# A change to a kernel

A Trainium2 kernel in raw Bass. Each change is traced through the code before it is run; then its result is given, and at the end why.

## The inputs

From the reference program:

~~~python
kernel_name = 'mk_adaln_d1_jaxref_r8_3658cc'
_drawn_inputs = setup_inputs
def setup_inputs(seed: int=0):
    np.random.seed(seed)
    _w = jnp.asarray
    def _L0_attn_setup():
        import jax, jax.numpy as jnp
        import numpy as np
        N_HEAD = 16
        EPS = 1e-06
        def _linear_attention(q, k, v):
            B, H, D = (q.shape[1], q.shape[2], q.shape[3])
            def step(carry, qkv_t):
                S, z = carry
                qt, kt, vt = qkv_t
                S = S + kt[..., :, None] * vt[..., None, :]
                z = z + kt
                num = jnp.einsum('bhi,bhij->bhj', qt, S)
                den = jnp.sum(qt * z, axis=-1, keepdims=True)
                return ((S, z), num / (den + EPS))
            S0 = jnp.zeros((B, H, D, D), q.dtype)
            z0 = jnp.zeros((B, H, D), q.dtype)
            _, y = jax.lax.scan(step, (S0, z0), (q, k, v))
            return y
        key = jax.random.key(seed)
        k1, k2, k3 = jax.random.split(key, 3)
        B, T, C = (2, 256, 128)
        x = jax.random.normal(k1, (B, T, C), dtype=jnp.float32)
        w_attn = jax.random.normal(k2, (C, 3 * C), dtype=jnp.float32) * 0.02
        w_proj = jax.random.normal(k3, (C, C), dtype=jnp.float32) * 0.02
        return {'x': x, 'w_attn': w_attn, 'w_proj': w_proj}
    _L0_attn_in = _L0_attn_setup()
    def _L0_ffn_setup():
        import jax, jax.numpy as jnp
        import numpy as np
        D = 128
        H = 512
        E = 8
        B, N = (2, 256)
        key = jax.random.key(seed)
        ks = jax.random.split(key, 5)
        x = jax.random.normal(ks[0], (B, N, D), dtype=jnp.float32)
        W1 = jax.random.normal(ks[1], (E, D, H), dtype=jnp.float32) / np.sqrt(D)
        W2 = jax.random.normal(ks[2], (E, H, D), dtype=jnp.float32) / np.sqrt(H)
        Wg = jax.random.normal(ks[3], (D, E), dtype=jnp.float32) / np.sqrt(D)
        bg = jax.random.normal(ks[4], (E,), dtype=jnp.float32) * 0.01
        return {'x': x, 'W1': W1, 'W2': W2, 'Wg': Wg, 'bg': bg}
    _L0_ffn_in = _L0_ffn_setup()
    _L0_c = _w((lambda *s: np.random.randn(*s).astype(np.float32) * 0.05)(2, 128))
    _L0_wmod = _w((lambda *s: np.random.randn(*s).astype(np.float32) * 0.05)(128, 6 * 128) * 128 ** (-0.5))
    _d = {'L0_attn_x': _L0_attn_in['x'], 'L0_attn_w_attn': _L0_attn_in['w_attn'], 'L0_attn_w_proj': _L0_attn_in['w_proj'], 'L0_ffn_W1': _L0_ffn_in['W1'], 'L0_ffn_W2': _L0_ffn_in['W2'], 'L0_ffn_Wg': _L0_ffn_in['Wg'], 'L0_ffn_bg': _L0_ffn_in['bg'], 'L0_c': _L0_c, 'L0_wmod': _L0_wmod}
    _x0 = _d['L0_attn_x']
    _d['L0_attn_x'] = jax.random.normal(jax.random.fold_in(jax.random.key(seed), 1), (2, 2048, 128), dtype=_x0.dtype)
    del _x0
    return _d
def setup_inputs(seed=0):
    import zlib
    import numpy as np
    out = dict(_drawn_inputs(seed))
    spreads = {}
    factors = {'L0_attn_w_attn': 8.0, 'L0_attn_w_proj': 8.0, 'L0_ffn_bg': 3.051}
    for name, (base, spread) in spreads.items():
        noise = np.random.default_rng([zlib.crc32(name.encode()), seed]).standard_normal(out[name].shape)
        drawn = base * np.exp(spread * noise) if base else spread * noise
        out[name] = jnp.asarray(drawn.astype(out[name].dtype))
    for name, factor in factors.items():
        out[name] = (out[name] * factor).astype(out[name].dtype)
    return out
~~~

## The kernel

This version passes the check below. Parts that the changes do not touch are left out, as marked.

~~~python
from contextlib import ExitStack
import concourse.bass as bass
from concourse import mybir
F32 = mybir.dt.float32
I32 = mybir.dt.int32
ALU = mybir.AluOpType
ACT = mybir.ActivationFunctionType
AX = mybir.AxisListType
B, T, C = 2, 2048, 128
HEADS, HD = 16, 8
E, HID = 8, 512
P = 128
NT = B * T // P
GT = 4
HEAD, TAIL = slice(0, 2 * GT), slice(2 * GT, NT)
FIRST, LAST = (0, 1), (2, 3)
G = NT // GT
L = 64
HC = HID // P
SLOT_TILES = NT + E - 1
EXPERT_TILES = NT + 1
# ... lines 22 to 32 stand in the diff
def wait_ge(eng, sem, value):
    if not isinstance(value, int) or value > 0:
        eng.wait_ge(sem, value)
class Count:
    def __init__(self, eng, sem, before=0):
        self.eng, self.sem, self.before, self.n = eng, sem, before, 0
    def link(self, *instructions):
        for ins in instructions:
            if ins is not None:
                self.n += 1
                ins.then_inc(self.sem, 1)
        self.eng.wait_ge(self.sem, self.before + self.n)
def build(nc, x, w_attn, w_proj, w1, w2, wg, bg, c, wmod, out):
    sorted_rows = nc.dram_tensor("sorted_rows", ((E * EXPERT_TILES + 1) * P, ROW), F32, kind="Internal").ap()
    with ExitStack() as ctx:
        def sb(name, shape, dt=F32):
            return ctx.enter_context(nc.sbuf_tensor(name, shape, dt))
        def sem(name):
            return ctx.enter_context(nc.semaphore(name))
        x_all = sb("x_all", [P, NT, C])
        row_buf = [sb(f"row_buf{n}", [P, GT, ROW]) for n in range(2)]
        w1_all = sb("w1_all", [P, E, HID])
# ... lines 55 to 62 left out
        c_col = sb("c_col", [P, B])
# ... lines 64 to 68 left out
        mod_bc = sb("mod_bc", [P, B, 4, C])
        gate_a = sb("gate_a", [P, B, 2, C])
        gate_s = sb("gate_s", [P, B, 2, C])
        ident = sb("ident", [P, P])
        ones = sb("ones", [P, P])
# ... lines 74 to 79 left out
        iota_tok = sb("iota_tok", [1, E, NT])
        iota_tile = sb("iota_tile", [1, ROUNDS * RING, E])
# ... lines 82 to 113 left out
        h2_t = sb("h2_t", [P, GT * P])
# ... lines 115 to 119 left out
        place = sb("place", [P, E, GT + 1])
# ... lines 121 to 123 left out
        region = sb("region", [1, E])
        tail_i = sb("tail_i", [1, E], I32)
        cnt = sb("cnt", [1, E])
        r_cmp = sb("r_cmp", [1, E, NT])
        tiles_e = sb("tiles_e", [1, E])
        tiles_cum = sb("tiles_cum", [1, E])
        t_cmp = sb("t_cmp", [1, ROUNDS * RING, E])
# ... lines 131 to 153 stand in the diff
            sem(n) for n in ("c_in", "wmod_in", "wqkv_in", "wproj_in", "wgate_in", "w1_in", "w2_in"))
        consts, masks = sem("consts"), sem("masks")
        c_exp_done, c_ready, cols_mm, mod_mm, quad_ready, mod_out, gate_chain, gates_ready = (
            sem(n) for n in ("c_exp_done", "c_ready", "cols_mm", "mod_mm", "quad_ready", "mod_out", "gate_chain",
                             "gates_ready"))
        var_ready, root_ready, norm_ready = sem("var_ready"), sem("root_ready"), sem("norm_ready")
        dve_chain, act_chain, pool_chain = sem("dve_chain"), sem("act_chain"), sem("pool_chain")
        xhat_ready, xt_mm, ht_ready = sem("xhat_ready"), sem("xt_mm"), sem("ht_ready")
# ... lines 162 to 164 left out
        v_ready, kn_ready, kq_ready, qz_ready, inv_ready, inv_mm, rden_ready = (
            sem(n) for n in ("v_ready", "kn_ready", "kq_ready", "qz_ready", "inv_ready", "inv_mm", "rden_ready"))
        score_mm, probs_ready = sem("score_mm"), sem("probs_ready")
        kv_mm, state_ready, y_mm, y_ready = (sem(n) for n in ("kv_mm", "state_ready", "y_mm", "y_ready"))
        proj_mm, x1_ready = sem("proj_mm"), sem("x1_ready")
        var2_ready, guess2_ready, norm2_ready, centred, plain_ready = (
            sem(n) for n in ("var2_ready", "guess2_ready", "norm2_ready", "centred", "plain_ready"))
        h2_ready, h2t_mm, h2t_ready, logit_mm, onehot_ready, rank_mm, slots_ready = (
# ... lines 173 to 186 stand in the diff
        x_v = x.rearrange("b (g s p) c -> b g p s c", s=2, p=P)
        out_rows = out.rearrange("b t c -> (b t) c")
        sorted_v = sorted_rows.rearrange("(n p) c -> n p c", p=P)
        blk = ctx.enter_context(nc.Block())
        @blk.sync
        def _(sp):
            with nc.allow_non_contiguous_dma(reason="256 values of c, by column"):
                sp.dma_start(c_col[:], c.rearrange("b c -> c b")).then_inc(c_in, 16)
            sp.dma_start(wmod_sb[:], wmod).then_inc(wmod_in, 16)
            for g in range(G):
                for b in range(B):
# ... lines 198 to 218 stand in the diff
                load(n, n % RING)
            for ring in range(RING):
                sp.wait_ge(row_out[ring], 16 * len(range(ring, SLOT_TILES, RING)))
        @blk.gpsimd
        def _(pool):
# ... lines 224 to 227 left out
            nc.gpsimd.affine_select(out=ident[:], in_=ident[:], compare_op=ALU.not_equal, fill=1.0, base=0,
                                    pattern=[[-1, P]], channel_multiplier=1).then_inc(consts, 1)
# ... lines 230 to 236 left out
            nc.gpsimd.affine_select(out=bl, in_=bl, compare_op=ALU.is_ge, fill=0.0, base=HD - 1,
                                    pattern=[[HD, HEADS], [0, HD]], channel_multiplier=-1).then_inc(masks, 1)
            chain.link(nc.gpsimd.memset(causal[:], 1.0))
            for half in range(2):
                rows = slice(L * half, L * half + L)
                nc.gpsimd.affine_select(out=causal[rows], in_=causal[rows], compare_op=ALU.is_ge, fill=0.0, base=0,
                                        pattern=[[0, QUADS], [1, L]], channel_multiplier=-1).then_inc(masks, 1)
                pool.wait_ge(masks, 2 + half)
            for n in range(2):
                nc.gpsimd.memset(v_m[n][:], 0.0).then_inc(masks, 1)
            for n in range(2):
                nc.gpsimd.memset(k_q[n][:], 0.0).then_inc(masks, 1)
# ... lines 249 to 261 stand in the diff
                           allow_small_or_imprecise_dtypes=True).then_inc(masks, 1)
            nc.gpsimd.iota(prefer[:], pattern=[[0, GT], [-1, E]], base=E, channel_multiplier=0,
                           allow_small_or_imprecise_dtypes=True).then_inc(masks, 1)
            nc.gpsimd.iota(counts[:], pattern=[[REGION, E], [0, GT + 1]], base=0, channel_multiplier=0,
# ... lines 266 to 271 stand in the diff
            gates = Count(pool, gate_chain)
            pool.wait_ge(var_ready, 2)
            nc.gpsimd.tensor_tensor(root[:, TAIL], var[:, TAIL], minus_half[:, 0:1].broadcast_to([P, NT - 2 * GT]), ALU.pow
                                    ).then_inc(root_ready, 1)
            pool.wait_ge(probs_ready, 2)
            for b in range(B):
# ... lines 278 to 282 left out
                gates.link(nc.gpsimd.tensor_tensor(g_in, gate_a[:, b], gate_s[:, b], ALU.mult))
            pool.wait_ge(wproj_in, 16)
            for b in range(B):
                last = nc.gpsimd.tensor_tensor(wproj_b[:, b], wproj[:], mod_bc[:, b, 0], ALU.mult)
# ... lines 287 to 292 stand in the diff
            def route_norm(r, par):
                ready = r + 1 if isinstance(r, int) else pool.to_reg(r + 1)
                x1, h2 = row_buf[par][:, :, C:2 * C], row_buf[par][:, :, 0:C]
                pool.wait_ge(masks, 2)
                pool.wait_ge(norm2_ready, ready)
                nc.gpsimd.tensor_tensor(h2, x1, mean2[:].unsqueeze(2).broadcast_to([P, GT, C]), ALU.subtract
                                        ).then_inc(centred, 1)
                pool.wait_ge(masks, 2)
                pool.wait_ge(centred, ready)
                nc.gpsimd.tensor_tensor(h2, h2, rstd2[:].unsqueeze(2).broadcast_to([P, GT, C]), ALU.mult
# ... lines 303 to 332 stand in the diff
                rows_out(n, n % RING)
        @blk.scalar
        def _(act):
# ... lines 336 to 401 left out
            def route_turned(r):
                act.wait_ge(h2t_mm, r + 1)
                nc.scalar.activation(h2_t[:], F0[:], ACT.Copy).then_inc(h2t_ready, 1)
# ... lines 405 to 433 left out
            with act.Fori(0, G // 2 - 2) as k:
                step(2 * k + 1, 1, Count(act, act_chain, before + 4 * k))
                step(2 * k + 2, 0, Count(act, act_chain, before + 4 * k + 2))
            chain.n = before + 2 * (G - 4)
# ... lines 438 to 469 stand in the diff
            chain = Count(dve, dve_chain)
            def spread(st, mean, diff, var, chain):
                V.tensor_tensor(diff, st[:, :, 1], st[:, :, 4], ALU.subtract)
# ... lines 473 to 540 left out
            def core_probs(g, s, b, quads=range(QUADS)):
                wait_ge(dve, y_mm, 4 * g + 2 * s - 1)
                for q in quads:
                    dve.wait_ge(score_mm, 16 * g + 8 * s + 4 * b + q + 1)
                    V.tensor_tensor(probs[:, s, b, q, :], score_bank[q % 2][:, 0:QUADS * L],
                                    causal[:].rearrange("p a t -> p (a t)"), ALU.mult).then_inc(probs_ready, 1)
            def core_state(g, u):
                dve.wait_ge(kv_mm, 4 * g + u + 1)
                V.tensor_tensor(state[:, u % 2].rearrange("p b (q h r) -> p (b q) h r", q=QUADS, h=2),
                                ST[:, 0:B * L].rearrange("p (n r) -> p n r", r=2 * HD).unsqueeze(2).broadcast_to(
                                    [P, B * QUADS, 2, 2 * HD]),
                                block_b[:].rearrange("p b (q h r) -> p (b q) h r", q=QUADS, h=2), ALU.mult
                                ).then_inc(state_ready, 1)
            def core_y(g, par, u):
# ... lines 555 to 559 left out
                V.tensor_tensor(y_n[:, s, :, L * half:L * half + L],
                                y_bank[half][:, 0:2 * L].rearrange("p (b t) -> p b t", b=B), r,
                                ALU.mult).then_inc(y_ready, 1)
            def core_x1(g, par, turn):
                if par:
                    dve.wait_ge(scattered[1], 16 * GT * turn + 16)
# ... lines 566 to 572 stand in the diff
            def route_stats(r, par, chain):
                dve.wait_ge(x1_ready, r + 2)
                for t in range(GT):
                    last = V.bn_stats(stats2[:, t, :], row_buf[par][:, t, C:2 * C])
                if not isinstance(r, int) or r:
                    dve.wait_ge(plain_ready, r)
                chain.link(last)
                spread(stats2[:], mean2[:], diff2[:], var2[:], chain).then_inc(var2_ready, 1)
            def route_newton(r, chain):
                dve.wait_ge(guess2_ready, r + 1)
                newton(rstd2[:], guess2[:], newton2[:], var2[:], chain).then_inc(norm2_ready, 1)
# ... lines 584 to 623 left out
            def rden_and_slots(f, r, par, chain, front, route):
# ... lines 625 to 632 left out
                    b = V.reciprocal(den_inv[:], den[:])
                if route:
                    a = V.tensor_tensor_scan(place[:].rearrange("p e n -> p (e n)"),
# ... lines 636 to 641 stand in the diff
                if front:
                    V.tensor_copy(qz[:].rearrange("p (n j) -> p n j", j=HD),
                                  den_inv[:].unsqueeze(2).broadcast_to([P, GT * HEADS, HD])).then_inc(inv_ready, 1)
                if route:
# ... lines 646 to 650 left out
                    V.tensor_copy(slot_i[par][:], slot_f[:]).then_inc(slots_ready, 1)
            LINKS = 3 + 3 + 1 + 7 + 7
            def step(g, par, turn, chain, front=True, route=True):
                f, fpar = g + 1, 1 - par
                n = chain.n
                core_probs(g, 0, 1, LAST)
# ... lines 657 to 674 stand in the diff
                core_y(g, par, 2)
                if front:
                    core_state(g, 4)
                    core_probs(f, 0, 0, FIRST)
                rden_and_slots(f, g - 1, 1 - par, chain, front, route)
                if front:
                    core_probs(f, 0, 0, LAST)
                core_y(g, par, 3)
# ... lines 683 to 688 stand in the diff
            front_elu_q(0, 0)
            front_elu_k(0, 0)
# ... lines 691 to 694 left out
            core_probs(0, 0, 1, FIRST)
            dve.wait_ge(root_ready, 2)
            first_rstd(TAIL)
# ... lines 698 to 781 stand in the diff
            pe.wait_ge(c_ready, 1)
            pe.wait_ge(wmod_in, 16)
# ... lines 784 to 787 left out
            mm(F2[:, 0:E], ones[0:1, :], bg_row[:], start=True, stop=True).then_inc(cols_mm, 1)
# ... lines 789 to 889 left out
            def route_turn(r, par, front=False):
                pe.wait_ge(h2_ready, r + 1)
                if front:
                    pe.wait_ge(v_ready, r + 3)
                for t in range(GT):
                    last = nc.tensor.transpose(F0[:, t * P:(t + 1) * P], row_buf[par][:, t, 0:C], ident[:])
                last.then_inc(h2t_mm, 1)
            def route_logits(r):
                pe.wait_ge(h2t_ready, r + 1)
                for t in range(GT):
                    last = mm(LOGIT[:, t * E:(t + 1) * E], h2_t[:, t * P:(t + 1) * P], wg_sb[:],
                              start=True, stop=True)
                last.then_inc(logit_mm, 1)
            def route_rank(r):
                pe.wait_ge(onehot_ready, r + 1)
                hot = onehot[:].rearrange("p n e -> p (n e)")
                mm(RANK, upper[:], hot, start=True, stop=True)
                mm(TOTAL, ones[:], hot, start=True, stop=True).then_inc(rank_mm, 1)
# ... lines 908 to 952 left out
            step(0, 0, route=False)
            with pe.Fori(0, G // 2 - 1) as k:
# ... lines 955 to 984 stand in the diff
                    if not edge or n + 2 < SLOT_TILES:
                        expert_turn(n + 2, (j + 2) % RING, k + (j + 2) // RING)
                    if not edge or n + 1 < SLOT_TILES:
# ... lines 988 to 998 stand in the diff
        'L0_wmod']
_OUTS = [((2, 2048, 128), 'float32')]
# ... lines 1001 to 1018 left out
~~~

## The check

Each version is built for the chip and then run in the instruction-level simulator with its race detector on. The run must end, and the outputs must be finite and agree with the reference within bounds. A version can fail by a data race, a semaphore race, a deadlock, NaN or inf, wrong values, a read of memory that it has not written, or a refusal by the build. The simulator fills memory that was never written with NaN and refuses most reads of bytes that still belong to an earlier tile. The race detector takes semaphore waits and drains, with what follows from them, as order. Queue order serves between TensorE's matmuls and transposes, except in the row-tile case below; on another engine it does not order a compute instruction's write after an earlier compute instruction's read, whatever the distance. It also counts as data races, when nothing orders them, two engines on one PSUM bank and 32-partition quadrant, reads included; two matmuls from different row tiles of one tiling mode into one bank and quadrant; and two Pool instructions in which different Q7 cores both read or both write the same 16 partitions, the cores being counted from each operand's start partition. A wait on an engine's compute instruction covers its earlier compute instructions. Most reads of SBUF or PSUM bytes last written under another tensor's name are refused, padding included.

## Change 1, to the kernel above

~~~diff
--- before.py
+++ after.py
@@ -22,11 +22,15 @@
 REGION = EXPERT_TILES * P
 CHUNKS = GT * P // L
 QUADS = 4
-ROW = 2 * C + 8
+ROW = 3 * C + 8
 NO_TOKEN = 8192
 RING = 6
 WBUFS = 3
 ROUNDS = -(-SLOT_TILES // RING)
+EARLY = GT * (G - 2) - (E - 1)
+OPEN = -(-EARLY // RING)
+CLOSING = 3
+TURN_AT, LOGITS_AT, RANK_AT, SCATTER_AT = 4, 5, 6, 6
 EPS = 1e-5
 DEN_EPS = 1e-6
 MOD_MIN = 0.25
@@ -131,23 +135,32 @@
         t_skip = sb("t_skip", [1, ROUNDS * RING, E])
         t_exp = sb("t_exp", [1, ROUNDS * RING])
         t_row = sb("t_row", [1, ROUNDS * RING])
+        digits = sb("digits", [1, ROUNDS * RING])
+        eights = sb("eights", [1, RING])
         code = sb("code", [1, ROUNDS])
         t_row_i = sb("t_row_i", [1, ROUNDS * RING], I32)
+        early_code = sb("early_code", [1, OPEN], I32)
         t_code = sb("t_code", [1, ROUNDS], I32)
+        full_e = sb("full_e", [1, E])
+        full_cum = sb("full_cum", [1, E])
+        done_e = sb("done_e", [1, E + 1])
+        done_step = sb("done_step", [1, E])
+        done_first = sb("done_first", [1, 1])
+        gelu_warm = sb("gelu_warm", [P, 1])
         flat_v = [v_m[n][:].rearrange("p n a c -> p (n a c)") for n in range(2)]
-        slot_row = [flat_v[0][:, n * ROW:(n + 1) * ROW] for n in range(RING)]
         gelu = [flat_v[1][:, n * HID:(n + 1) * HID].rearrange("p (k c) -> p k c", k=HC) for n in range(2)]
         flat_q = [q_m[n][:].rearrange("p a t -> p (a t)") for n in range(2)]
         y_row = [flat_q[0][:, n * C:(n + 1) * C] for n in range(RING)]
-        gb_sel, y_gated, h_col = ([flat_q[1][:, (2 * i + n) * P:(2 * i + n + 1) * P] for n in range(2)]
-                                  for i in range(3))
+        slot_row = [flat_v[0][:, n * ROW:(n + 1) * ROW] for n in range(RING - 1)] + [flat_q[0][:, RING * C:RING * C + ROW]]
+        y_gated, h_col = ([flat_q[1][:, (2 * i + n) * P:(2 * i + n + 1) * P] for n in range(2)]
+                          for i in range(2))
         w1_cur = [k_q[0][:, n, :] for n in range(WBUFS)]
         w2_cur = [k_q[1][:, n, :].rearrange("p (k c) -> p k c", k=HC) for n in range(WBUFS)]
         slot_token = [sb(f"slot_token{n}", [P, 1], I32) for n in range(RING)]
-        gb_diff = sb("gb_diff", [P, C])
         bank = [ctx.enter_context(nc.psum_tensor(f"bank{n}", [P, 512], F32)) for n in range(8)]
         F0, F1, F2, S0, S1, ST, Y0, Y1 = bank
         score_bank, y_bank = [S0, S1], [Y0, Y1]
+        turn_bank, up_bank, down_bank = [F1, F2], [S0, S1], [Y0, Y1, ST]
         LOGIT, RANK, TOTAL = (F0[:, i * GT * E:(i + 1) * GT * E] for i in range(3))
         x_in = [sem(f"x_in{g}") for g in range(G)]
         c_in, wmod_in, wqkv_in, wproj_in, wgate_in, w1_in, w2_in = (
@@ -173,14 +186,15 @@
             sem(n) for n in ("h2_ready", "h2t_mm", "h2t_ready", "logit_mm", "onehot_ready", "rank_mm",
                              "slots_ready"))
         scattered = [sem(f"scattered{n}") for n in range(2)]
-        tails_ready, table_ready, closed = sem("tails_ready"), sem("table_ready"), sem("closed")
+        early_rows, early_codes, rows_ready, codes_ready = (
+            sem(n) for n in ("early_rows", "early_codes", "rows_ready", "codes_ready"))
+        tails_ready, closed, gate_rows = sem("tails_ready"), sem("closed"), sem("gate_rows")
         row_in = [sem(f"row_in{n}") for n in range(RING)]
         row_mm, col_ready, w1c_ready, w2c_ready, up_mm, gelu_ready, down_mm, gated_ready, yrow_ready = (
             sem(n) for n in ("row_mm", "col_ready", "w1c_ready", "w2c_ready", "up_mm", "gelu_ready", "down_mm",
                              "gated_ready", "yrow_ready"))
         row_out = [sem(f"row_out{n}") for n in range(RING)]
         def close_runs(eng, queue_experts):
-            eng.wait_ge(tails_ready, 1)
             for e in queue_experts:
                 row = eng.value_load(tail_i[0:1, e:e + 1], min_val=e * REGION, max_val=e * REGION + NT * P)
                 eng.dma_start(sorted_rows[bass.ds(row, P)], zeros[:]).then_inc(closed, 16)
@@ -198,21 +212,33 @@
                     sp.dma_start(x_all[:, GT * g + 2 * b:GT * g + 2 * b + 2, :], x_v[b, g]).then_inc(x_in[g], 16)
             sp.dma_start(w1_all[:], w1.rearrange("e d h -> d e h")).then_inc(w1_in, 16)
             sp.dma_start(w2_all[:], w2.rearrange("e (k p) d -> p e k d", p=P)).then_inc(w2_in, 16)
-            close_runs(sp, range(0, E, 2))
-            sp.wait_ge(table_ready, 1)
             def load(n, ring):
                 tile = sp.value_load(t_row_i[0:1, n:n + 1] if isinstance(n, int) else t_row_i[0:1, bass.ds(n, 1)],
                                      min_val=0, max_val=E * EXPERT_TILES)
-                if isinstance(n, int) and n == 0:
-                    sp.wait_ge(closed, 16 * E)
-                    for half in range(2):
-                        sp.wait_ge(scattered[half], 16 * (NT // 2 + half))
                 wait_ge(sp, yrow_ready, n - RING + 1)
                 sp.dma_start(slot_row[ring], sorted_v[bass.ds(tile, 1)].rearrange("o p c -> p (o c)")
                              ).then_inc(row_in[ring], 16)
-            for ring in range(RING):
-                load(ring, ring)
-            with sp.Fori(1, ROUNDS - 1) as k:
+            sp.wait_ge(early_rows, 1)
+            sp.wait_ge(y_mm, 1 + 4 * (G - 1))
+            sp.wait_ge(score_mm, 16 * (G - 1))
+            for half in range(2):
+                sp.wait_ge(scattered[half], 16 * (GT * (G // 2 - 1) + half))
+            for n in range(EARLY - CLOSING - 2):
+                load(n, n % RING)
+            sp.wait_ge(tails_ready, 1)
+            close_runs(sp, range(E // 2))
+            for n in range(EARLY - CLOSING - 2, EARLY - CLOSING):
+                load(n, n % RING)
+            close_runs(sp, range(E // 2, E))
+            for n in range(EARLY - CLOSING, EARLY):
+                load(n, n % RING)
+            sp.wait_ge(rows_ready, 1)
+            sp.wait_ge(closed, 16 * E)
+            for half in range(2):
+                sp.wait_ge(scattered[half], 16 * (NT // 2 + half))
+            for n in range(EARLY, RING * OPEN):
+                load(n, n % RING)
+            with sp.Fori(OPEN, ROUNDS - 1) as k:
                 for ring in range(RING):
                     load(RING * k + ring, ring)
             for n in range(RING * (ROUNDS - 1), SLOT_TILES):
@@ -249,13 +275,11 @@
             for n in range(2):
                 nc.gpsimd.memset(k_n[n][:], 0.0).then_inc(masks, 1)
             for n in range(2):
-                chain.link(nc.gpsimd.memset(row_buf[n][:, :, 2 * C:ROW], 0.0))
+                chain.link(nc.gpsimd.memset(row_buf[n][:, :, 3 * C:ROW], 0.0))
                 meta = row_buf[n][:].rearrange("p (b s) r -> p b s r", b=B)
-                chain.link(nc.gpsimd.iota(meta[:, :, :, 2 * C], pattern=[[T, B], [P, 2]],
+                chain.link(nc.gpsimd.iota(meta[:, :, :, 3 * C], pattern=[[T, B], [P, 2]],
                                           base=-NO_TOKEN - n * 2 * P, channel_multiplier=1,
                                           allow_small_or_imprecise_dtypes=True))
-                chain.link(nc.gpsimd.iota(meta[:, :, :, 2 * C + 1], pattern=[[1, B], [0, 2]], base=0,
-                                          channel_multiplier=0, allow_small_or_imprecise_dtypes=True))
             nc.gpsimd.iota(iota_tok[:], pattern=[[0, E], [P, NT]], base=0, channel_multiplier=0,
                            allow_small_or_imprecise_dtypes=True).then_inc(masks, 1)
             nc.gpsimd.iota(iota_tile[:], pattern=[[1, ROUNDS * RING], [0, E]], base=0, channel_multiplier=0,
@@ -266,6 +290,9 @@
                            allow_small_or_imprecise_dtypes=True).then_inc(masks, 1)
             nc.gpsimd.iota(region[:], pattern=[[REGION, E]], base=0, channel_multiplier=0,
                            allow_small_or_imprecise_dtypes=True).then_inc(masks, 1)
+            for j in range(RING):
+                chain.link(nc.gpsimd.memset(eights[:, j:j + 1], float(E ** j)))
+            chain.link(nc.gpsimd.memset(done_e[:], 0.0))
             chain.link(nc.gpsimd.memset(minus_half[:], -0.5))
             chain.link(nc.gpsimd.memset(carry[:], 1.0))
             nc.gpsimd.memset(carry[:, :, 0:1], 0.0).then_inc(masks, 1)
@@ -287,6 +314,10 @@
             gates.link(last)
             nc.gpsimd.tensor_scalar(mod_bc[:, :, 2, :], mod_bc[:, :, 2, :], 1.0, None, ALU.add
                                     ).then_inc(gates_ready, 1)
+            for n in range(2):
+                nc.gpsimd.tensor_copy(row_buf[n][:, :, 2 * C:3 * C].rearrange("p (b s) c -> p b s c", b=B),
+                                      mod_bc[:, :, 3, :].unsqueeze(2).broadcast_to([P, B, 2, C])
+                                      ).then_inc(gate_rows, 1)
             def route_root(r):
                 pool.wait_ge(var2_ready, r + 1)
                 nc.gpsimd.tensor_tensor(guess2[:], var2[:], minus_half[:], ALU.pow).then_inc(guess2_ready, 1)
@@ -303,30 +334,35 @@
                                         ).then_inc(plain_ready, 1)
             def route_scatter(r, par):
                 there = r + 1 if isinstance(r, int) else pool.to_reg(r + 1)
-                pool.wait_ge(masks, 12)
+                pool.wait_ge(gate_rows, 2)
                 pool.wait_ge(slots_ready, there)
                 for t in range(GT):
                     pool.indirect_dma_start(sorted_rows,
                                             bass.IndirectOffsetOnAxis(ap=slot_i[par][:, t:t + 1], axis=0),
                                             row_buf[par][:, t, :], None).then_inc(scattered[par], 16)
-            def route(r, par, norm=True):
+            def route(r, par):
                 route_root(r)
-                if norm:
-                    route_norm(r, par)
+                route_norm(r, par)
                 route_scatter(r, par)
             with pool.Fori(0, G // 2 - 1) as k:
                 route(2 * k, 0)
                 route(2 * k + 1, 1)
-            route(G - 2, 0)
-            route(G - 1, 1, norm=False)
+            route_root(G - 2)
+            route_norm(G - 2, 0)
+            route_root(G - 1)
+            route_scatter(G - 2, 0)
             def rows_out(n, ring):
                 ready = n + 1 if isinstance(n, int) else pool.to_reg(n + 1)
-                pool.wait_ge(scattered[0], 16 * NT // 2)
+                pool.wait_ge(gate_rows, 2)
                 pool.wait_ge(yrow_ready, ready)
                 pool.indirect_dma_start(out_rows, bass.IndirectOffsetOnAxis(ap=slot_token[ring][:], axis=0),
                                         y_row[ring], None, bounds_check=B * T - 1, oob_is_err=False
                                         ).then_inc(row_out[ring], 16)
-            with pool.Fori(0, ROUNDS - 1) as k:
+            for n in range(RING * OPEN):
+                if n == SCATTER_AT:
+                    route_scatter(G - 1, 1)
+                rows_out(n, n % RING)
+            with pool.Fori(OPEN, ROUNDS - 1) as k:
                 for ring in range(RING):
                     rows_out(RING * k + ring, ring)
             for n in range(RING * (ROUNDS - 1), SLOT_TILES):
@@ -438,32 +474,60 @@
             step(G - 3, 1, chain)
             step(G - 2, 0, chain, norm=False)
             step(G - 1, 1, None, front=False, norm=False)
-            route_turned(G - 1)
-            close_runs(act, range(1, E, 2))
-            act.wait_ge(logit_mm, G)
-            nc.scalar.activation(h2_t[:, 0:1], c_col[:, 0:1], ACT.Gelu_apprx_tanh)
+            nc.scalar.activation(gelu_warm[:], c_col[:, 0:1], ACT.Gelu_apprx_tanh)
+            def pick_w1(n, wbuf, code, j):
+                wait_ge(act, up_mm, n - WBUFS + 1)
+                nc.scalar.activation(w1_cur[wbuf], w1_all[:, bass.ds((code >> (3 * j)) & (E - 1), 1)].rearrange(
+                    "p o h -> p (o h)"), ACT.Copy).then_inc(w1c_ready, 1)
             def column(n, par):
                 wait_ge(act, up_mm, n - 1)
                 act.wait_ge(row_mm, n + 1)
-                nc.scalar.activation(h_col[par], [F0, F1][par][:, 0:P], ACT.Copy).then_inc(col_ready, 1)
+                nc.scalar.activation(h_col[par], turn_bank[par][:, 0:P], ACT.Copy).then_inc(col_ready, 1)
             def hidden(n, par):
                 wait_ge(act, down_mm, n - 1)
                 act.wait_ge(up_mm, n + 1)
-                nc.scalar.activation(gelu[par], [S0, S1][par][:].rearrange("p (k c) -> p k c", k=HC),
+                nc.scalar.activation(gelu[par], up_bank[par][:].rearrange("p (k c) -> p k c", k=HC),
                                      ACT.Gelu_apprx_tanh).then_inc(gelu_ready, 1)
+            def load_code(codes, k):
+                return act.value_load(codes[0:1, k:k + 1] if isinstance(k, int) else codes[0:1, bass.ds(k, 1)],
+                                      min_val=0, max_val=E ** RING - 1)
+            act.wait_ge(w1_in, 16)
+            act.wait_ge(score_mm, 16 * (G - 1))
+            act.wait_ge(early_codes, 1)
+            first = [load_code(early_code, k) for k in range(OPEN)]
+            for n in range(WBUFS):
+                pick_w1(n, n, first[0], n)
+            column(0, 0)
+            column(1, 1)
+            for n in range(RING * OPEN):
+                hidden(n, n % 2)
+                column(n + 2, n % 2)
+                if n == TURN_AT + 1:
+                    route_turned(G - 1)
+                ahead = n + WBUFS
+                if ahead < EARLY:
+                    pick_w1(ahead, ahead % WBUFS, first[ahead // RING], ahead % RING)
+                else:
+                    if ahead == EARLY:
+                        act.wait_ge(codes_ready, 1)
+                    if ahead == EARLY or ahead % RING == 0:
+                        then = load_code(t_code, ahead // RING)
+                    pick_w1(ahead, ahead % WBUFS, then, ahead % RING)
             def experts(k, edge):
+                code = load_code(t_code, k)
                 for j in range(RING):
                     n = RING * k + j
-                    if edge < 1 or n < SLOT_TILES:
+                    if not edge or n < SLOT_TILES:
                         hidden(n, j % 2)
-                    if edge < 1 or n + 2 < SLOT_TILES:
+                    if not edge or n + 2 < SLOT_TILES:
                         column(n + 2, j % 2)
-            column(0, 0)
-            column(1, 1)
-            experts(0, 0)
-            with act.Fori(1, ROUNDS - 1) as k:
-                experts(k, 0)
-            experts(ROUNDS - 1, 1)
+                    if j == RING - WBUFS and not edge:
+                        code = load_code(t_code, k + 1)
+                    if not edge or n + WBUFS < SLOT_TILES:
+                        pick_w1(n + WBUFS, j % WBUFS, code, (j + WBUFS) % RING)
+            with act.Fori(OPEN, ROUNDS - 1) as k:
+                experts(k, False)
+            experts(ROUNDS - 1, True)
         @blk.vector
         def _(dve):
             V = nc.vector
@@ -566,7 +630,7 @@
                 elif not isinstance(g, int) or g:
                     dve.wait_ge(scattered[0], 16 * GT * turn)
                 if not isinstance(g, int) or g:
-                    V.tensor_scalar(row_buf[par][:, :, 2 * C], row_buf[par][:, :, 2 * C], 4.0 * P, None, ALU.add)
+                    V.tensor_scalar(row_buf[par][:, :, 3 * C], row_buf[par][:, :, 3 * C], 4.0 * P, None, ALU.add)
                 dve.wait_ge(proj_mm, g + 1)
                 V.tensor_tensor(row_buf[par][:, :, C:2 * C], x_all[:, bass.ds(GT * g, GT), :],
                                 F0[:].rearrange("p (t c) -> p t c", t=GT), ALU.add).then_inc(x1_ready, 1)
@@ -636,6 +700,8 @@
                                              carry[:].rearrange("p e n -> p (e n)"),
                                              counts[:].rearrange("p e n -> p (e n)"), 0.0, ALU.mult, ALU.add)
                 chain.link(a if route else None, b if front else None)
+                if route and isinstance(r, int) and r == G - 1:
+                    V.tensor_copy(tail_i[:], place[0:1, :, GT]).then_inc(tails_ready, 1)
                 if route:
                     a = V.tensor_tensor(pick_row[:], RANK.rearrange("p (n e) -> p n e", e=E),
                                         place[:, :, 0:GT].rearrange("p e n -> p n e"), ALU.add)
@@ -657,18 +723,24 @@
                 if route:
                     route_stats(g - 1, 1 - par, chain)
                 core_y(g, par, 0)
+                if not front:
+                    early_full(chain)
+                    core_state(g, 2)
+                    core_probs(g, 1, 0, FIRST)
                 if route:
                     route_newton(g - 1, chain)
                 if front:
                     front_elu_q(f, fpar)
                     front_elu_k(f, fpar)
-                core_state(g, 2)
-                core_probs(g, 1, 0, FIRST)
+                    core_state(g, 2)
+                    core_probs(g, 1, 0, FIRST)
                 core_probs(g, 1, 0, LAST)
                 core_y(g, par, 1)
                 if route:
                     route_modulate(g - 1, 1 - par, chain)
                 core_probs(g, 1, 1, FIRST)
+                if not front:
+                    early_table(chain)
                 core_probs(g, 1, 1, LAST)
                 core_state(g, 3)
                 z_and_argmax(f, fpar, g - 1, chain, front, route)
@@ -683,6 +755,8 @@
                 if front:
                     core_state(f, 1)
                     core_probs(f, 0, 1, FIRST)
+                else:
+                    first_w2()
                 core_x1(g, par, turn)
                 if front and route:
                     assert chain.n - n == LINKS, chain.n - n
@@ -698,84 +772,141 @@
             step(0, 0, 0, chain, route=False)
             dve.wait_ge(masks, 15)
             dve.wait_ge(gates_ready, 1)
-            V.tensor_tensor(gb_diff[:], mod_bc[:, 1, 3], mod_bc[:, 0, 3], ALU.subtract)
             before = chain.n
             with dve.Fori(0, G // 2 - 1) as k:
                 step(2 * k + 1, 1, k, Count(dve, dve_chain, before + 2 * LINKS * k))
                 step(2 * k + 2, 0, k + 1, Count(dve, dve_chain, before + 2 * LINKS * k + LINKS))
             chain.n = before + LINKS * (G - 2)
-            step(G - 1, 1, G // 2 - 1, chain, front=False)
-            route_stats(G - 1, 1, chain)
-            route_newton(G - 1, chain)
-            dve.wait_ge(norm2_ready, G)
-            route_modulate(G - 1, 1, chain, norm=True)
-            z_and_argmax(G, 0, G - 1, chain, False, True)
-            rden_and_slots(G, G - 1, 1, chain, False, True)
-            V.tensor_copy(tail_i[:], place[0:1, :, GT]).then_inc(tails_ready, 1)
-            chain.link(V.tensor_tensor(cnt[:], place[0:1, :, GT], region[:], ALU.subtract))
-            chain.link(V.tensor_tensor(r_cmp[:], cnt[:].unsqueeze(2).broadcast_to([1, E, NT]), iota_tok[:], ALU.is_gt))
-            chain.link(V.tensor_reduce(tiles_e[:], r_cmp[:], AX.X, ALU.add))
-            chain.link(V.tensor_tensor_scan(tiles_cum[:], ones[0:1, 0:1].broadcast_to([1, E]), tiles_e[:], 0.0,
-                                            ALU.mult, ALU.add))
-            V.tensor_scalar(tiles_e[:], tiles_e[:], -1.0, float(EXPERT_TILES), ALU.mult, ALU.add)
-            chain.link(V.tensor_tensor(t_cmp[:], tiles_cum[:].unsqueeze(1).broadcast_to([1, ROUNDS * RING, E]),
-                                       iota_tile[:], ALU.is_le))
-            V.tensor_reduce(t_exp[:], t_cmp[:], AX.X, ALU.add)
-            chain.link(V.tensor_tensor(t_skip[:], t_cmp[:], tiles_e[:].unsqueeze(1).broadcast_to(
-                [1, ROUNDS * RING, E]), ALU.mult))
-            V.tensor_scalar(t_exp[:], t_exp[:], float(E - 1), None, ALU.min)
-            chain.link(V.tensor_reduce(t_row[:], t_skip[:], AX.X, ALU.add))
-            chain.link(V.tensor_tensor(t_row[:], t_row[:], iota_tile[:, :, 0], ALU.add))
-            chain.link(V.tensor_scalar(t_row[:], t_row[:], float(E * EXPERT_TILES), None, ALU.min))
-            V.tensor_copy(t_row_i[:], t_row[:]).then_inc(table_ready, 1)
-            t_ring = t_exp[:].rearrange("o (n r) -> o n r", r=RING)
-            chain.link(V.scalar_tensor_tensor(out=code[:], in0=t_ring[:, :, RING - 1], scalar=float(E),
-                                              in1=t_ring[:, :, RING - 2],
-                                              op0=ALU.mult, op1=ALU.add))
-            for j in range(RING - 3, -1, -1):
-                chain.link(V.scalar_tensor_tensor(out=code[:], in0=code[:], scalar=float(E), in1=t_ring[:, :, j],
-                                                  op0=ALU.mult, op1=ALU.add))
-            chain.link(V.tensor_copy(t_code[:], code[:]))
-            dve.wait_ge(w1_in, 16)
-            dve.wait_ge(w2_in, 16)
-            def pick_w1(n, wbuf, code, j):
-                wait_ge(dve, up_mm, n - WBUFS + 1)
-                V.tensor_copy(w1_cur[wbuf], w1_all[:, bass.ds((code >> (3 * j)) & (E - 1), 1)].rearrange(
-                    "p o h -> p (o h)")).then_inc(w1c_ready, 1)
+            def early_full(chain):
+                chain.link(V.scalar_tensor_tensor(out=cnt[:], in0=place[0:1, :, GT], scalar=-float(P), in1=region[:],
+                                                  op0=ALU.add, op1=ALU.subtract))
+                chain.link(V.tensor_tensor(r_cmp[:], cnt[:].unsqueeze(2).broadcast_to([1, E, NT]), iota_tok[:],
+                                           ALU.is_ge))
+                chain.link(V.tensor_reduce(full_e[:], r_cmp[:], AX.X, ALU.add))
+                V.tensor_scalar(tiles_e[:], full_e[:], -1.0, float(EXPERT_TILES), ALU.mult, ALU.add)
+                chain.link(V.tensor_tensor_scan(full_cum[:], ones[0:1, 0:1].broadcast_to([1, E]), full_e[:], 0.0,
+                                                ALU.mult, ALU.add))
+            def early_table(chain):
+                n = OPEN * RING
+                chain.link(V.tensor_tensor(t_cmp[:, 0:n], full_cum[:].unsqueeze(1).broadcast_to([1, n, E]),
+                                           iota_tile[:, 0:n], ALU.is_le))
+                a = V.tensor_tensor(t_skip[:, 0:n], t_cmp[:, 0:n], tiles_e[:].unsqueeze(1).broadcast_to([1, n, E]),
+                                    ALU.mult)
+                chain.link(a, V.tensor_reduce(t_exp[:, 0:n], t_cmp[:, 0:n], AX.X, ALU.add))
+                a = V.tensor_reduce(t_row[:, 0:n], t_skip[:, 0:n], AX.X, ALU.add)
+                chain.link(a, V.tensor_tensor(
+                    digits[:, 0:n].rearrange("o (k r) -> o k r", r=RING),
+                    t_exp[:, 0:n].rearrange("o (k r) -> o k r", r=RING),
+                    eights[:].unsqueeze(1).broadcast_to([1, OPEN, RING]), ALU.mult))
+                V.tensor_tensor(t_row_i[:, 0:EARLY], t_row[:, 0:EARLY], iota_tile[:, 0:EARLY, 0], ALU.add
+                                ).then_inc(early_rows, 1)
+                chain.link(V.tensor_reduce(code[:, 0:OPEN], digits[:, 0:n].rearrange("o (k r) -> o k r", r=RING), AX.X,
+                                           ALU.add))
+                V.tensor_copy(early_code[:], code[:, 0:OPEN]).then_inc(early_codes, 1)
+            def early_done(chain):
+                chain.link(V.tensor_tensor(done_step[:], full_e[:], full_cum[:], ALU.subtract))
+                chain.link(V.tensor_scalar(done_step[:], done_step[:], float(EARLY), 0.0, ALU.add, ALU.max))
+                chain.link(V.tensor_tensor(done_e[:, 0:E], done_step[:], full_e[:], ALU.min))
+                V.tensor_scalar(done_first[:], done_e[:, 0:1], -float(EARLY), None, ALU.add)
+                chain.link(V.tensor_tensor(done_step[:], done_e[:, 1:E + 1], done_e[:, 0:E], ALU.subtract))
+            def late_rest(chain):
+                chain.link(V.tensor_tensor(cnt[:], place[0:1, :, GT], region[:], ALU.subtract))
+                chain.link(V.tensor_tensor(r_cmp[:], cnt[:].unsqueeze(2).broadcast_to([1, E, NT]), iota_tok[:],
+                                           ALU.is_gt))
+                chain.link(V.tensor_reduce(tiles_e[:], r_cmp[:], AX.X, ALU.add))
+                chain.link(V.tensor_tensor(tiles_e[:], tiles_e[:], done_e[:, 0:E], ALU.subtract))
+                V.scalar_tensor_tensor(out=done_step[:], in0=done_step[:], scalar=float(EXPERT_TILES), in1=tiles_e[:],
+                                       op0=ALU.add, op1=ALU.subtract)
+                chain.link(V.tensor_tensor_scan(tiles_cum[:], ones[0:1, 0:1].broadcast_to([1, E]), tiles_e[:],
+                                                float(EARLY), ALU.mult, ALU.add))
+            def late_table(chain):
+                k = OPEN - 1
+                n, rounds = slice(RING * k, RING * ROUNDS), ROUNDS - k
+                tiles = RING * rounds
+                chain.link(V.tensor_tensor(t_cmp[:, n], tiles_cum[:].unsqueeze(1).broadcast_to([1, tiles, E]),
+                                           iota_tile[:, n], ALU.is_le))
+                a = V.tensor_tensor(t_skip[:, n], t_cmp[:, n], done_step[:].unsqueeze(1).broadcast_to([1, tiles, E]),
+                                    ALU.mult)
+                chain.link(a, V.tensor_reduce(t_exp[:, n], t_cmp[:, n], AX.X, ALU.add))
+                a = V.tensor_reduce(t_row[:, n], t_skip[:, n], AX.X, ALU.add)
+                chain.link(a, V.tensor_scalar(t_exp[:, n], t_exp[:, n], float(E - 1), None, ALU.min))
+                a = V.scalar_tensor_tensor(out=t_row[:, n], in0=t_row[:, n], scalar=done_first[:], in1=iota_tile[:, n, 0],
+                                           op0=ALU.add, op1=ALU.add)
+                chain.link(a, V.tensor_tensor(
+                    digits[:, n].rearrange("o (k r) -> o k r", r=RING),
+                    t_exp[:, n].rearrange("o (k r) -> o k r", r=RING),
+                    eights[:].unsqueeze(1).broadcast_to([1, rounds, RING]), ALU.mult))
+                late = slice(EARLY, RING * ROUNDS)
+                V.tensor_scalar(t_row_i[:, late], t_row[:, late], float(E * EXPERT_TILES), None, ALU.min
+                                ).then_inc(rows_ready, 1)
+                chain.link(V.tensor_reduce(code[:, k:ROUNDS], digits[:, n].rearrange("o (k r) -> o k r", r=RING), AX.X,
+                                           ALU.add))
+                V.tensor_copy(t_code[:, k:ROUNDS], code[:, k:ROUNDS]).then_inc(codes_ready, 1)
+            def load_code(codes, k):
+                return dve.value_load(codes[0:1, k:k + 1] if isinstance(k, int) else codes[0:1, bass.ds(k, 1)],
+                                      min_val=0, max_val=E ** RING - 1)
             def pick_w2(n, wbuf, code, j):
                 wait_ge(dve, down_mm, n - WBUFS + 1)
                 V.tensor_copy(w2_cur[wbuf], w2_all[:, bass.ds((code >> (3 * j)) & (E - 1), 1)].rearrange(
                     "p o k c -> p (o k) c")).then_inc(w2c_ready, 1)
-            def finish(n, par, ring, k):
+            def finish(n, par, ring, bank, k):
                 row = slot_row[ring]
                 wait_ge(dve, row_in[ring], 16 * k + 16)
-                V.scalar_tensor_tensor(out=gb_sel[par], in0=gb_diff[:], scalar=row[:, 2 * C + 1:2 * C + 2],
-                                       in1=mod_bc[:, 0, 3], op0=ALU.mult, op1=ALU.add).then_inc(gated_ready, 1)
                 wait_ge(dve, row_out[ring], 16 * k)
-                V.tensor_scalar(slot_token[ring][:], row[:, 2 * C:2 * C + 1], float(NO_TOKEN), None, ALU.add)
+                V.tensor_scalar(slot_token[ring][:], row[:, 3 * C:3 * C + 1], float(NO_TOKEN), None, ALU.add)
                 dve.wait_ge(down_mm, n + 1)
-                dve.wait_ge(gated_ready, 2 * n + 1)
-                V.tensor_tensor(y_gated[par], [Y0, Y1][par][:, 0:C], gb_sel[par], ALU.mult
+                V.tensor_tensor(y_gated[par], down_bank[bank][:, 0:C], row[:, 2 * C:3 * C], ALU.mult
                                 ).then_inc(gated_ready, 1)
-                dve.wait_ge(gated_ready, 2 * n + 2)
+                dve.wait_ge(gated_ready, n + 1)
                 V.tensor_tensor(y_row[ring], y_gated[par], row[:, C:2 * C], ALU.add).then_inc(yrow_ready, 1)
+            first = []
+            def first_w2():
+                dve.wait_ge(w2_in, 16)
+                dve.wait_ge(early_codes, 1)
+                first.extend(load_code(early_code, k) for k in range(OPEN))
+                pick_w2(0, 0, first[0], 0)
+            def early_slot(n):
+                finish(n, n % 2, n % RING, n % WBUFS, n // RING)
+                ahead = n + WBUFS
+                if ahead < EARLY:
+                    pick_w2(ahead, ahead % WBUFS, first[ahead // RING], ahead % RING)
+            step(G - 1, 1, G // 2 - 1, chain, front=False)
+            route_stats(G - 1, 1, chain)
+            pick_w2(1, 1, first[0], 1)
+            pick_w2(2, 2, first[0], 2)
+            early_done(chain)
+            route_newton(G - 1, chain)
+            early_slot(0)
+            dve.wait_ge(norm2_ready, G)
+            route_modulate(G - 1, 1, chain, norm=True)
+            for n in range(1, LOGITS_AT):
+                early_slot(n)
+            z_and_argmax(G, 0, G - 1, chain, False, True)
+            for n in range(LOGITS_AT, RANK_AT):
+                early_slot(n)
+            rden_and_slots(G, G - 1, 1, chain, False, True)
+            early_slot(RANK_AT)
+            late_rest(chain)
+            early_slot(RANK_AT + 1)
+            late_table(chain)
+            for n in range(RANK_AT + 2, EARLY - WBUFS):
+                early_slot(n)
+            dve.wait_ge(codes_ready, 1)
+            then = load_code(t_code, OPEN - 1)
+            for n in range(EARLY - WBUFS, RING * OPEN - WBUFS):
+                early_slot(n)
+                ahead = n + WBUFS
+                pick_w2(ahead, ahead % WBUFS, then, ahead % RING)
             def experts(k, edge):
-                code = dve.value_load(t_code[0:1, bass.ds(k, 1)] if not isinstance(k, int) else t_code[0:1, k:k + 1],
-                                      min_val=0, max_val=E ** RING - 1)
+                code = load_code(t_code, k)
                 for j in range(RING):
                     n = RING * k + j
-                    there = not edge or n < SLOT_TILES
-                    if there:
-                        pick_w1(n, j % WBUFS, code, j)
+                    if not edge or n < SLOT_TILES:
                         pick_w2(n, j % WBUFS, code, j)
-                    if not isinstance(n, int) or 3 <= n < SLOT_TILES + 3:
-                        finish(n - 3, (j + 1) % 2, (j - 3) % RING, k if j >= 3 else k - 1)
-            experts(0, False)
-            with dve.Fori(1, ROUNDS - 1) as k:
+                    finish(n - 3, (j + 1) % 2, (j - 3) % RING, j % WBUFS, k if j >= 3 else k - 1)
+            with dve.Fori(OPEN, ROUNDS - 1) as k:
                 experts(k, False)
             experts(ROUNDS - 1, True)
-            for n in range(RING * ROUNDS - 3, SLOT_TILES):
-                finish(n, n % 2, n % RING, ROUNDS - 1)
         @blk.tensor
         def _(pe):
             mm = nc.tensor.matmul
@@ -955,30 +1086,40 @@
                 step(2 * k + 1, 1)
                 step(2 * k + 2, 0)
             step(G - 1, 1, front=False)
-            route_turn(G - 1, 1)
-            route_logits(G - 1)
-            route_rank(G - 1)
-            pe.wait_ge(slots_ready, G)
             def expert_turn(n, ring, k):
                 pe.wait_ge(row_in[ring], 16 * k + 16)
                 wait_ge(pe, col_ready, n - 1)
-                nc.tensor.transpose([F0, F1][ring % 2][:, 0:P], slot_row[ring][:, 0:C], ident[:]).then_inc(row_mm, 1)
+                nc.tensor.transpose(turn_bank[ring % 2][:, 0:P], slot_row[ring][:, 0:C], ident[:]).then_inc(row_mm, 1)
             def expert_up(n, par, wbuf):
                 pe.wait_ge(w1c_ready, n + 1)
                 pe.wait_ge(col_ready, n + 1)
                 wait_ge(pe, gelu_ready, n - 1)
                 for j in range(HC):
-                    last = mm([S0, S1][par][:, j * P:(j + 1) * P], w1_cur[wbuf][:, j * P:(j + 1) * P], h_col[par],
+                    last = mm(up_bank[par][:, j * P:(j + 1) * P], w1_cur[wbuf][:, j * P:(j + 1) * P], h_col[par],
                               start=True, stop=True)
                 last.then_inc(up_mm, 1)
             def expert_down(n, par, wbuf):
                 pe.wait_ge(gelu_ready, n + 1)
                 pe.wait_ge(w2c_ready, n + 1)
-                wait_ge(pe, gated_ready, 2 * n - 2)
+                wait_ge(pe, gated_ready, n - 2)
                 for j in range(HC):
-                    last = mm([Y0, Y1][par][:, 0:C], gelu[par][:, j, :], w2_cur[wbuf][:, j, :], start=(j == 0),
+                    last = mm(down_bank[wbuf][:, 0:C], gelu[par][:, j, :], w2_cur[wbuf][:, j, :], start=(j == 0),
                               stop=(j == HC - 1))
                 last.then_inc(down_mm, 1)
+            pe.wait_ge(rden_ready, G)
+            expert_turn(0, 0, 0)
+            expert_turn(1, 1, 0)
+            expert_up(0, 0, 0)
+            for n in range(RING * OPEN):
+                if n == LOGITS_AT:
+                    route_logits(G - 1)
+                if n == RANK_AT:
+                    route_rank(G - 1)
+                expert_turn(n + 2, (n + 2) % RING, (n + 2) // RING)
+                expert_up(n + 1, (n + 1) % 2, (n + 1) % WBUFS)
+                if n == TURN_AT:
+                    route_turn(G - 1, 1)
+                expert_down(n, n % 2, n % WBUFS)
             def experts(k, edge):
                 for j in range(RING):
                     n = RING * k + j
@@ -988,11 +1129,7 @@
                         expert_up(n + 1, (j + 1) % 2, (j + 1) % WBUFS)
                     if not edge or n < SLOT_TILES:
                         expert_down(n, j % 2, j % WBUFS)
-            expert_turn(0, 0, 0)
-            expert_turn(1, 1, 0)
-            expert_up(0, 0, 0)
-            experts(0, False)
-            with pe.Fori(1, ROUNDS - 1) as k:
+            with pe.Fori(OPEN, ROUNDS - 1) as k:
                 experts(k, False)
             experts(ROUNDS - 1, True)
 _INS = ['L0_attn_x', 'L0_attn_w_attn', 'L0_attn_w_proj', 'L0_ffn_W1', 'L0_ffn_W2', 'L0_ffn_Wg', 'L0_ffn_bg', 'L0_c',
~~~

### Trace

1. The diff in order.
- Constants: `ROW` becomes 392. `EARLY` = 4*6-7 = 17, `OPEN` = 3, `ROUNDS` = 7, `SLOT_TILES` = 39. `TURN_AT, LOGITS_AT, RANK_AT, SCATTER_AT` = 4, 5, 6, 6.
- Buffers: small tables are added, `slot_row[5]` moves into `q_m[0]`, `gb_sel` goes, `y_gated` and `h_col` shift.
- Banks: turn F1/F2, up S0/S1, down Y0/Y1/ST.
- Semaphores: `early_rows`, `early_codes`, `rows_ready`, `codes_ready`, `gate_rows` are added. `gated_ready` now counts one per slot.
- SP: 17 early loads, all eight closings, then the late loads.
- Pool: the gate copy into `row_buf` columns 256:384, root(7) ahead of scatter(6), scatter(7) before `rows_out(6)`.
- ACT: takes `pick_w1`, and `route_turned(7)` moves inside the early slot loop.
- DVE: early and late tables, and early slots interleaved with route 7.
- PE: turn, logits and rank of route 7 are interleaved with expert slots 4 to 6.

2. Early table arithmetic. `early_full` runs in step 7 before route 6 rewrites `place`, so `place[0,:,GT]` holds the counts of groups 0 to 5, which is 24 tiles of rows. The compare `(place - 128) - region >= 128*i` counts floor(cnt/128) tiles. At most 7 tiles are lost to remainders, so at least 17 are full. For n < 17 `t_exp` is at most 7 and `t_row` = sum of (33 - full) over finished experts, plus n, which is the right tile. Slot 17 can give digit 8 only if exactly 17 tiles are full. That would put code 2 above `max_val`, but it needs an extreme set of remainders. The read of `place` sits in a `chain.link`, so the later scan's write is ordered after it.

3. Is `eights` or `done_e` read unwritten? Pool writes both with links before the memset of `carry[:, :, 0:1]`, which is the 15th `masks` increment (1 for `bl`, 2 causal, 2 `v_m`, 2 `k_q`, 2 `k_n`, then `iota_tok`, `iota_tile`, `prefer`, `counts`, `region`, `carry`). DVE passes `dve.wait_ge(masks, 15)` before step 1. Closed.

4. Metadata and gate columns. The memset now starts at 3*C, the iota writes 3*C, and the gate copies fill 2*C:3*C. Scatter waits `gate_rows` 2. A zero row still yields `NO_TOKEN`, since the column read is 3*C. The definition of `zeros` is left out, so its width is not judged. The definition of `g_in`, which the last writer of `mod_bc[:, :, 3]` writes, is also left out.

5. Do early loads meet rows that scatters still write? SP waits `scattered[0]` >= 192 and `scattered[1]` >= 208, which is groups 0 to 5 plus the extra 16. DVE `core_x1(6)` waits for the same 192 and `core_x1(7)` for the same 208 before `slots_ready` 7 and 8 respectively can let groups 6 and 7 go, so no other increments can fill those counts. The later groups write past the full tiles. Closings start at the final tails, also past them.

6. Reused storage. `slot_row` in `v_m[0]` and `q_m[0]` follows `y_mm` 29 and `score_mm` 112, the last y of step 6 and all scores of step 6. `w1_cur` is in `k_q[0]`, after `score_mm` 112. `w2_cur` is in `k_q[1]`: `first_w2` follows the last `core_probs` of step 7, which waits `score_mm` 128. `gelu` in `v_m[1]` is written after `up_mm` 1, which PE issues after step 7. No conflict is visible in the printed lines.

7. SP progress. Loads 0 to 11 need at most `yrow_ready` 6, that is slot 5, and DVE finishes slot 5 before `rden_and_slots(7)`. Then `tails_ready` arrives. Loads 12 to 16 need `yrow_ready` 7 to 11. SP's own order has no cycle with DVE's.

8. Pool progress. `route_root(7)` waits `var2_ready` 8, from `route_stats(7)` after step 7. Of the scatters, step 7 itself needs only `scattered[1]` 208, from route 5. Scatter(6) follows with `slots_ready` 7. Scatter(7) comes before `rows_out(6)` and needs `slots_ready` 8, which DVE gives after slot 5. No cycle here.

9. PE against ACT around route 7. PE issues turns 0 and 1 and up(0), then per n: optional logits, optional rank, `expert_turn(n + 2)`, `expert_up(n + 1)`, optional `route_turn`, `expert_down(n)`.
- n = 0: turn 2 (`row_mm` 3), up 1 (`up_mm` 2), down 0.
- n = 3: turn 5 (`row_mm` 6), up 4, down 3.
- n = 4: turn 6 (`row_mm` 7), up 5 (`up_mm` 6), `route_turn(7)` (`h2t_mm` 8), down 4 (`down_mm` 5).
- n = 5: `if n == LOGITS_AT: route_logits(G - 1)` stands first. It executes `pe.wait_ge(h2t_ready, r + 1)`, that is 8. Only behind it comes `expert_turn(7)`, which would make `row_mm` 8.

10. Who makes `h2t_ready` 8? Only `route_turned(G - 1)` on ACT. Its place is `if n == TURN_AT + 1`, n = 5, after `hidden(n, n % 2)` and `column(n + 2, n % 2)`. ACT at n = 4 runs hidden(4), column(6) with `row_mm` 7 satisfied, then `pick_w1(7)` with `up_mm` 5 satisfied. At n = 5 hidden(5) needs `down_mm` 4 and `up_mm` 6, both met. Then column(7) executes `act.wait_ge(row_mm, n + 1)` with n = 7, so it needs `row_mm` >= 8.

11. Could another increment open either wait? `row_mm` is incremented only by `expert_turn`; turns 0 to 6 give 7. `h2t_ready` gets one increment per route, and the loop's wait of r+1 for route r means routes 0 to 6 give exactly 7. ACT therefore holds at column(7) for PE's turn 7, and PE holds at logits(7) for ACT's `route_turned(7)`, which is queued behind column(7). ACT and TensorE both take their waits in stream order, and the Trainium skill allows TensorE only to pull a weight load ahead; matmuls keep program order. The cycle is closed on every schedule.

12. The rest follows. DVE runs slots 1 to 4 and then stops in `z_and_argmax(7)`, waiting for `logit_mm` 8, so SP and Pool stall too. The late table does not matter for this outcome: with `done_first`, `done_step` and a scan seeded at 17, its linked reads and writes look consistent, and `t_row_i[17:]` is disjoint from the entries SP reads early.

13. Weighing: the digit-8 case is improbable, and the hidden definitions give no evidence of a fault. The certain fault is the two-engine cycle at slot 5, between `route_logits(G - 1)` ahead of `expert_turn(7)` and `column(7)` ahead of `route_turned(G - 1)`. No printed line shows a race met earlier. The forecast is a deadlock.

Verdict before the run: it deadlocks (chance of passing: 3 in 100).

### Result

The version deadlocked.

~~~text
DeadlockException: Deadlock detected!
simulate(): machine quiescent with 32 timeline(s) still parked — deadlock:
  core 0 I-1546: parked on SemWait { wait: SyncWait { sync_type: semaphore, id: 186, ant_name: Some("row_mm"), wait_mode: sem_ge_imm, wait_value: Some(8), wait_reg: None }, receive_overhead_ns: 8 }
  core 0 I-2958: parked on SemWait { wait: SyncWait { sync_type: semaphore, id: 167, ant_name: Some("logit_mm"), wait_mode: sem_ge_imm, wait_value: Some(8), wait_reg: None }, receive_overhead_ns: 7 }
[cut]
~~~

## Trying a fix

Steps 9 to 11 hold. `row_mm` at 8 in the message is the wait in `column(7)`; `logit_mm` at 8 is the wait in `z_and_argmax(7)`, downstream. The `TURN_AT + 1` placement of `route_turned(G - 1)` sets the cycle off, so it must run before `column(7)`. The message is cut.

~~~diff
--- before.py
+++ after.py
@@ -503,5 +503,5 @@
                 hidden(n, n % 2)
                 column(n + 2, n % 2)
-                if n == TURN_AT + 1:
+                if n == TURN_AT:
                     route_turned(G - 1)
                 ahead = n + WBUFS
~~~

ACT now reaches `route_turned(G - 1)` after `column(6)`. PE has issued turn 6 and up 5, and its `route_turn` needs only `h2_ready` 8, reached after slot 0. Then `h2t_ready` 8 frees the logits and turn 7. Rank waits for argmax, which needs slots 1 to 4, and Pool gets `slots_ready` 8 after slot 5. No further cycle shows. The late tables, never run so far, and the left-out lines could hide a race or wrong values. Chance of passing: 85 in 100.

The patched version passed the check.

The run confirms that `route_turned(G - 1)` at `TURN_AT` breaks the cycle and that no fault appears behind it; the patched version was not run on a chip. It cures the fault and gives up `pick_w1(7)` and `hidden(5)` ahead of the `h2t_mm` wait. "must run before `column(7)`" is too strong: `route_logits(G - 1)` behind `expert_turn(7)` would also break the cycle. The `z_and_argmax` reading guesses at a left-out body.

## Why change 1 failed

A hand-off may not be queued behind a wait whose increment comes, from the partner or through further engines, only after that hand-off. The rule follows from stream order: the Trainium skill on PSUM and TensorE gives ScalarE a strict FIFO and TensorE matmuls in program order, so a chip would hang as well (not run). Before the change, ACT ran `route_turned(G - 1)` ahead of every `column`, and PE finished route 7 ahead of every `expert_turn`.

The trace in hindsight. Steps 9 to 11 decided it, and they hold. Step 12 placed DVE's stop in `z_and_argmax`, whose body is left out; the message confirms the value 8 but does not name the function. Step 4 left the width of `zeros` and the writer of `mod_bc[:, :, 3]` open, and step 12 judged the late table only briefly. The patched version keeps all of these and passes, which settles them for the tested inputs. The digit-8 case of step 2 is also still in the patched version and remains unsettled for other inputs.

To carry over. When a leftover stage is interleaved into a software pipeline on several in-order engines, write out each engine's wait and increment order for the trip where it is inserted. Check that no engine's hand-off stands behind a wait for work that another engine issues only after that hand-off, received directly or through further engines.
